# A change to a kernel

A Trainium2 kernel in raw Bass. Each change is traced through the code before it is run; then its result is given, and at the end why.

## The inputs

From the reference program:

~~~python
kernel_name = 'mk_hybrid_d2_jaxref_r8_12bae8'
~~~

The reference program's inputs, by name, type and shape:

~~~text
L0_attn_a_x: float32 [2, 512, 512]
L0_attn_a_w_q: float32 [512, 512]
L0_attn_a_w_k: float32 [512, 512]
L0_attn_a_w_v: float32 [512, 512]
L0_attn_a_w_o: float32 [512, 512]
L0_attn_b_W_in: float32 [2048, 512]
L0_attn_b_conv_w: float32 [1024, 4]
L0_attn_b_conv_b: float32 [1024]
L0_attn_b_W_x: float32 [64, 1024]
L0_attn_b_W_dt: float32 [1024, 32]
L0_attn_b_b_dt: float32 [1024]
L0_attn_b_A_log: float32 [1024, 16]
L0_attn_b_D: float32 [1024]
L0_attn_b_W_out: float32 [512, 1024]
L0_ffn_w_gate: float32 [1376, 512]
L0_ffn_b_gate: float32 [1376]
L0_ffn_w_up: float32 [1376, 512]
L0_ffn_b_up: float32 [1376]
L0_ffn_w_down: float32 [512, 1376]
L0_ffn_b_down: float32 [512]
L1_attn_a_wq: float32 [4096, 512]
L1_attn_a_wk: float32 [1024, 512]
L1_attn_a_wv: float32 [1024, 512]
L1_attn_a_wo: float32 [512, 4096]
L1_attn_b_w_gate: float32 [1376, 512]
L1_attn_b_w_up: float32 [1376, 512]
L1_attn_b_w_down: float32 [512, 1376]
L1_ffn_route_w: float32 [8, 512]
L1_ffn_A: float32 [8, 16, 512]
L1_ffn_Bw: float32 [8, 512, 16]
~~~

## The kernel

This version passes the check below. Parts that the changes do not touch are left out, as marked.

~~~python
from contextlib import ExitStack
import numpy as np
import concourse.bass as bass
from concourse import mybir
F32 = mybir.dt.float32
F32R = mybir.dt.float32r
I32 = mybir.dt.int32
BF16 = mybir.dt.bfloat16
ALU = mybir.AluOpType
ACT = mybir.ActivationFunctionType
AX = mybir.AxisListType
P = 128
B, L, H = 2, 512, 512
TT, HC = L // P, H // P
INTER = 1376
FK = -(-INTER // P)
D_IN, N_ST, R_DT, K_CONV = 1024, 16, 32, 4
DT = D_IN // P
A_HEADS, A_DK = 32, 16
G_KV, G_REP, G_HD = 8, 4, 128
GH = G_KV * G_REP
SYS, IMG = 35, 107
E, R_LORA = 8, 16
EW = E * R_LORA + E
A_QUADS = A_HEADS // 4
A_ROWS = 3 * A_DK
A_LAG = 6
A_VW = 32
BITS = 5
ARENA = 19300
TOPK = INTER // 2
TK_W = [512, 512, INTER - 1024]
LN_EPS, RMS_EPS = 1e-5, 1e-6
RING, RING_IN = 8, 4
HL = L // 2
QS = 8
NG = 4
SEG = HL + 1
G_RING = 3
def unit_names():
    names = [("aq", m) for m in range(HC)] + [("ak", m) for m in range(HC)]
    names += [("av", c) for c in range(HC)] + [("ao", c) for c in range(HC)]
    names += [(w, k) for k in range(FK) for w in ("fg", "fu", "fd")]
    names += [(w, i) for i in range(DT) for w in ("mx", "mg", "mo")]
    names += [("gv", i) for i in range(2 * HC)] + [("gk", g) for g in range(G_KV)]
    names += [(w, h) for h in range(G_KV * G_REP) for w in ("gq", "go")]
    names += [(w, j, c) for j in range(len(TK_W)) for w in ("tg", "tu") for c in range(HC)]
    names += [("td", k) for k in range(FK)]
    return names
UNIT_AT = {n: i for i, n in enumerate(unit_names())}
def schedule():
    s = []
    def ffn(b):
        s = []
        for k in range(FK + 1):
            s += [("fproj", b, k), ("fmul", b, k)] if k < FK else []
            s += [("fdown", b, k - 1)] if k else []
        return s
    def scan(b):
        return [("scan", b, half, i, q) for half in range(2) for i in range(DT) for q in range(N_ST // QS)]
    def back(b):
        return [("mback", b, i) for i in range(DT + 1)]
    def front(b):
        return [("mproj", b), ("mssm", b), ("mturn", b)]
    def mix(a, c):
        out, done = [], 0
        for n, item in enumerate(a):
            out.append(item)
            want = (n + 1) * len(c) // len(a)
            out += c[done:want]
            done = want
        return out
# ... lines 73 to 112 left out
def scan_group(b, half, i, g):
    return ((2 * b + half) * DT + i) * (N_ST // NG) + g
def columns(widths):
    at, out = 0, {}
    for name, w in widths:
        out[name] = (at, at + w)
        at += w
    return out, at
CONST, CONST_W = columns([("ident", P), ("mask", P), ("key_scale", P), ("cos", L), ("sin", L), ("rev", E)])
SMALL, SMALL_W = columns([("b_gate", FK), ("b_up", FK), ("conv_w", DT * K_CONV), ("conv_b", DT), ("b_dt", DT), ("D", DT),
                          ("A_log", DT * N_ST), ("W_x", DT * 64), ("W_dt", D_IN), ("route_A", HC * (E * R_LORA + E)), ("Bw", H)])
SEMS = """const_in small_in bdown_in x_in_0 x_in_1 x_out unit_in_0 unit_in_1 unit_in_2 unit_in_3
unit_hi unit_split unit_used consts_ready eps_set negA_exp dve_step act_step x_added
ln_stat ln_sqrt ln_rows ln_turned ln_hi ln_lo
a_proj a_hi a_lo a_stack_out_0 a_stack_out_1 a_stack_in_0 a_stack_in_1 a_stack_in_2 a_v a_v_kept a_ones a_kept_ones
a_scores a_max a_max_split a_max_turned a_max_rows a_max_in_0 a_max_in_1 a_ones_in a_scores_T a_exp a_values a_quad_kept a_quad_turned a_normed o_turned o_hi o_lo a_out
f_gate f_up f_gated f_mul f_split f_acc
m_proj m_pad_zero m_pad m_conv m_silu m_ssm m_ssm_kept m_rms_in m_rms_sqrt m_rows m_turned m_rows_kept m_bc_out m_bc_in_0 m_bc_in_1
m_dt_pre m_dt_exp m_dt_ln m_dt_clip m_dt_sub m_dtx m_dA m_u m_h m_hc m_y m_y_kept
g_v g_v_kept g_k g_q g_swap g_cos g_rot g_roped g_q_high g_k_split g_q_split g_scores g_shift g_exp g_p g_turned g_pT_act g_pT_dve
g_values g_hi g_lo g_out
l_h l_read l_wh l_turned l_kept l_out
k_bits k_cand k_count k_mask k_gate k_up k_silu k_up_kept k_abs k_masked k_turned k_hi k_lo k_acc
""".split()
def added_by_row(items):
    per = dict(attn_out=TT, gqa=TT * G_KV, lora=TT, topk=TT)
    total, done = 0, {}
    for it in items:
        n = per.get(it[0], 0)
        if it[0] == "fdown" and it[2] == FK - 1 or it[0] == "mback" and it[2] == DT:
            n = TT
        total += n
        done[it[1]] = total if n else done.get(it[1], 0)
    return done
def hybrid_layers(nc, x_d, units_d, const_d, small_d, bdown_d, out_d):
# ... lines 148 to 152 left out
    for it in items:
        first_unit.append(n)
        n += len(item_units(it))
    with ExitStack() as ctx:
        def sb(name, shape, dt=F32):
            return ctx.enter_context(nc.sbuf_tensor(name, shape, dt))
        s = {n: ctx.enter_context(nc.semaphore(n)) for n in SEMS}
# ... lines 160 to 183 left out
        f_g = sb("f_g", [P, 512])
        f_s = sb("f_s", [P, 512])
        f_hi = sb("f_hi", [P, 2, 512], F32R)
        f_lo = sb("f_lo", [P, 2, 512], F32R)
# ... lines 188 to 190 left out
        def cut(stage, words, parts=1, dt=F32):
            at = cuts.get(stage, 0)
            cuts[stage] = at + words
            base, size = areas["rows" if stage in ("n", "l", "m_rows") else "stages"]
            assert cuts[stage] <= size, (stage, cuts[stage])
            t = nc.alloc_sbuf_tensor_at(f"{stage}_{at}", [P, words * 4 // mybir.dt.size(dt)], dt, offset=base + 4 * at, align_bytes=4)
            return t[:, :] if parts == 1 else t[:, :].rearrange("p (a c) -> p a c", a=parts)
# ... lines 198 to 213 left out
        m_e, m_l, m_dt = cut("m_rows", 2 * HL, 2), cut("m_rows", 2 * HL, 2), cut("m_rows", 4 * HL, 4)
        m_v, m_dtx = cut("m", 2 * HL, 2), cut("m", 2 * HL, 2)
        m_dA, m_st = cut("m", 2 * NG * SEG, 2 * NG), cut("m", G_RING * NG * SEG, G_RING * NG)
# ... lines 217 to 249 left out
        ps = ctx.enter_context(nc.psum_tensor("ps", [P, 8, 512], F32))
        def col(name, lo=0, hi=None):
            a, b = (CONST if name in CONST else SMALL)[name]
            t = const if name in CONST else small
            return t[:, a + lo:(a + hi if hi is not None else b)]
        def across(ap, n):
            return ap.unsqueeze(ap.ndim).broadcast_to(list(ap.shape) + [n])
        ident = col("ident")
        stack_d = nc.dram_tensor("stack_scratch", (B, 2, 3, A_HEADS, A_DK, L), F32, kind="Internal").ap()
        bc_d = nc.dram_tensor("bc_scratch", (B, 2 * N_ST, L), F32, kind="Internal").ap()
        def counting(eng, step=None):
            made, seen, uses = {}, {}, {}
            def did(ins, sem=None):
                sem = step if sem is None else sem
                ins.then_inc(sem, 1)
                made[sem.name] = made.get(sem.name, 0) + 1
                eng.wait_ge(sem, made[sem.name])
            def go(ins, sem=None):
                sem = step if sem is None else sem
                ins.then_inc(sem, 1)
                made[sem.name] = made.get(sem.name, 0) + 1
            def own(sem, back):
                if made.get(sem.name, 0) > back:
                    eng.wait_ge(sem, made[sem.name] - back)
            def need(sem, k=1):
                seen[sem.name] = seen.get(sem.name, 0) + k
                eng.wait_ge(sem, seen[sem.name])
            def reuse(name, sem, depth=1, step=1):
                uses[name] = uses.get(name, 0) + 1
                if uses[name] > depth:
                    eng.wait_ge(sem, step * (uses[name] - depth))
            def f_reuse():
                uses["f"] = uses.get("f", 0) + 1
                if uses["f"] > 2:
                    eng.wait_ge(s["unit_used"], down_units[uses["f"] - 3] + 1)
            def skip_f():
                uses["f"] = uses.get("f", 0) + 1
# ... lines 287 to 294 left out
            def load_units(upto):
                while at["u"] < min(upto, len(order)):
                    u = at["u"]
                    if u >= RING_IN:
                        sp.wait_ge(s["unit_split"], u - RING_IN + 1)
                    sp.dma_start(w_in[:, u % RING_IN], units_d[UNIT_AT[order[u]]]).then_inc(unit_in[u % RING_IN], 16)
                    at["u"] += 1
            def load_bc(b, half, q):
                for r in (q * QS, q * QS + 4, N_ST + q * QS, N_ST + q * QS + 4):
                    sp.dma_start(m_bc[:, r:r + 4], bc_d[b, r:r + 4, half * HL:(half + 1) * HL].partition_broadcast(P))\
                        .then_inc(bc_in[q], 16)
# ... lines 306 to 319 left out
                                c["need"](sem)
# ... lines 321 to 327 left out
                    def load_quad(j):
                        if j > 2:
                            sp.wait_ge(s["a_scores_T"], 4 * A_HEADS * b + 16 * (j - 2))
                        for qk, dst in ((0, a_q), (1, a_k)):
                            for h in range(4):
                                row = h % 2 * 64
                                sp.dma_start(dst[row:row + A_ROWS, j % 3 * 2 + h // 2].bitcast(F32), stack_d[b, qk, :, 4 * j + h])\
                                    .then_inc(stack_in[j % 3], 16)
# ... lines 336 to 374 left out
            def split_units(upto):
                while at["u"] < min(upto, len(order)):
                    u = at["u"]
                    raw, r = w_in[:, u % RING_IN], u % RING
                    pool.wait_ge(unit_in[u % RING_IN], 16 * (u // RING_IN + 1))
                    if u >= RING:
                        pool.wait_ge(s["unit_used"], u - RING + 1)
                    c["did"](nc.gpsimd.tensor_scalar(w_hi[:, r], raw, 1.0, 1.0, ALU.mult, ALU.mult), s["unit_hi"])
                    c["did"](nc.gpsimd.tensor_tensor(w_lo[:, r], raw, w_hi[:, r].bitcast(F32), ALU.subtract), s["unit_split"])
                    at["u"] += 1
# ... lines 385 to 389 left out
                        c["did"](nc.gpsimd.tensor_tensor(k_s[:, t], k_u[:, t], k_abs[:, t], ALU.mult), s["k_masked"])
# ... lines 391 to 399 left out
                        c["did"](nc.gpsimd.tensor_tensor(sw, sw, col("sin"), ALU.mult), s["g_rot"])
# ... lines 401 to 404 left out
                            c["did"](nc.gpsimd.tensor_tensor(g_q_lo[:, r], g_qk[:, r], g_q_hi[:, r].bitcast(F32), ALU.subtract), s["g_q_split"])
# ... lines 406 to 410 left out
        def _(pe):
            c = counting(pe)
            need = c["need"]
            T = nc.tensor
            drains, drained = {}, {}
            at = {"u": 0, "owed": 0, "stacks": [0, 0, 0], "maxima": [0, 0], "ones": 0}
            def claim(bank, sem):
                if bank in drained:
                    pe.wait_ge(*drained[bank])
                drains[sem.name] = drains.get(sem.name, 0) + 1
                drained[bank] = (sem, drains[sem.name])
                return ps[:, bank]
            def mm(out, lhsT, rhs, start, stop, sem=None):
                ins = T.matmul(out, lhsT, rhs, start=start, stop=stop)
                if sem is not None:
                    ins.then_inc(sem, 1)
                elif at["owed"]:
                    ins.then_inc(s["unit_used"], at["owed"])
                    at["owed"] = 0
            def mm3(out, lhi, llo, rhi, rlo, start, stop, sem=None):
                mm(out, llo, rhi, start, False)
                mm(out, lhi, rlo, False, False)
                mm(out, lhi, rhi, False, stop, sem)
            def turn(out, in_, sem=None):
                ins = T.transpose(out, in_, ident)
                if sem is not None:
                    ins.then_inc(sem, 1)
            def unit(name, ahead=0):
                u = at["u"] + ahead
                assert order[u] == name, (order[u], name)
                pe.wait_ge(s["unit_split"], u + 1)
                return w_hi[:, u % RING], w_lo[:, u % RING]
            def release(k=1):
                at["u"] += k
                at["owed"] += k
            def project(bank_ap, name, b, sem):
                hi, lo = unit(name)
                for k in range(HC):
                    w = slice(k * P, (k + 1) * P)
                    mm3(bank_ap, hi[:, w], lo[:, w], hT_hi[:, b, k], hT_lo[:, b, k], k == 0, k == HC - 1,
                        sem if k == HC - 1 else None)
                release()
            def rows(bank_ap, names, src_hi, src_lo, t, width, sem):
                for k in range(HC):
                    hi, lo = unit(names[k], k)
                    w = slice(t * P, (t + 1) * P)
                    mm3(bank_ap[:, 0:width], src_hi[:, k, w], src_lo[:, k, w], hi[:, 0:width], lo[:, 0:width],
                        k == 0, k == HC - 1, sem if k == HC - 1 else None)
            def turn_tiles(src, turned, drain):
                for k in range(HC):
                    o = claim(k, drain)
                    for t in range(TT):
                        turn(o[:, t * P:(t + 1) * P], src[:, t, k * P:(k + 1) * P], turned if t == TT - 1 else None)
            def ln(b):
                need(s["ln_rows"], TT)
                turn_tiles(xn, s["ln_turned"], s["ln_lo"])
                need(s["ln_lo"], HC)
            def attn_qkv(b):
                for w in ("aq", "ak"):
                    for m in range(HC):
                        project(claim(4 + m % 2, s["a_lo"]), (w, m), b, s["a_proj"])
                for t in range(TT):
                    rows(claim(t, s["a_v_kept"]), [("av", k) for k in range(HC)], hT_hi[:, b], hT_lo[:, b], t, H, s["a_v"])
                release(HC)
                need(s["a_v_kept"], TT)
            def attn_heads(b):
                if b == 0:
                    need(s["a_kept_ones"], 2 * TT)
                def maxima(k):
                    j, bank = k // TT - 1, 6 + (k // TT - 1) % 2
                    if k % TT == 0 and 0 <= j < A_QUADS:
                        need(s["a_max_split"])
                        turn(claim(bank, s["a_max_rows"])[0:32, 0:P], a_max_hl[:, j % 2].bitcast(F32), s["a_max_turned"])
                for k in range(TT * A_QUADS + A_LAG + 3):
# ... lines 485 to 524 left out
                    if kQ >= 0 and kQ % TT == 0:
                        o = claim(6 + kQ // TT % 2, s["a_normed"])
                        for t in range(TT):
                            turn(o[:, t * P:(t + 1) * P], a_quad[:, t * P:(t + 1) * P], s["a_quad_turned"] if t == TT - 1 else None)
            def attn_out(b):
                need(s["a_normed"], A_HEADS // 4)
                turn_tiles(a_o, s["o_turned"], s["o_lo"])
                need(s["o_lo"], HC)
                for t in range(TT):
                    rows(claim(4 + t % 2, s["x_added"]), [("ao", k) for k in range(HC)], a_oT_hi, a_oT_lo, t, H, s["a_out"])
                release(HC)
            def down(name, k, last, split, acc, kp=P):
                need(split)
                hi, lo = unit(name)
                for t in range(TT):
                    if k == 0:
                        claim(t, s["x_added"])
                    w = slice(t * P, (t + 1) * P)
                    mm3(ps[:, t], f_hi[0:kp, k % 2, w], f_lo[0:kp, k % 2, w], hi[0:kp], lo[0:kp], k == 0, k == last,
                        acc if k == last else None)
                release()
            def fproj(b, k):
                project(claim(4, s["f_gated"]), ("fg", k), b, s["f_gate"])
                project(claim(5, s["f_mul"]), ("fu", k), b, s["f_up"])
            def fdown(b, k):
                down(("fd", k), k, FK - 1, s["f_split"], s["f_acc"])
            def mproj(b):
                for i in range(DT):
                    project(claim(4 + i % 2, s["m_pad"]), ("mx", i), b, s["m_proj"])
            def mssm(b):
                need(s["m_silu"], DT)
                claim(6, s["m_ssm_kept"])
                for t in range(TT):
                    for i in range(DT):
                        mm(ps[:, 6, t * 64:(t + 1) * 64], m_xs[:, i, t * P:(t + 1) * P], col("W_x", i * 64, (i + 1) * 64),
                           i == 0, i == DT - 1, s["m_ssm"] if (t, i) == (TT - 1, DT - 1) else None)
            def mturn(b):
                need(s["m_rows"])
                o = claim(7, s["m_rows_kept"])
                for t in range(TT):
                    turn(o[0:64, t * P:(t + 1) * P], m_ssm[:, t], s["m_turned"] if t == TT - 1 else None)
            def scan_first(b):
                need(s["m_rows_kept"])
            def scan(b, half, i, q):
                def time_steps(i):
                    o = claim(6, s["m_dt_clip"])
                    for r in range(2):
                        mm(o[:, r * HL:(r + 1) * HL], col("W_dt", (i + r) * P, (i + r + 1) * P)[0:R_DT],
                           m_ssmT[0:R_DT, half * HL:(half + 1) * HL], True, True, s["m_dt_pre"] if r else None)
                if (half, i, q) == (0, 0, 0):
                    scan_first(b)
                if (i, q) == (0, 0):
                    time_steps(0)
                if q == 0:
                    if i % 2 and i + 1 < DT:
                        time_steps(i + 1)
                    claim(7, s["m_y_kept"])
                for g in range(q * QS // NG, (q + 1) * QS // NG):
                    need(s["m_hc"])
                    slot = scan_group(b, half, i, g) % G_RING * NG
                    for r in range(NG):
                        st = g * NG + r
                        mm(ps[:, 7, 0:HL], ident, m_st[:, slot + r, 1:SEG], st == 0, st == N_ST - 1, s["m_y"] if r == NG - 1 else None)
            def mback(b, i):
                if i < DT:
                    project(claim(4 + i % 2, s["f_gated"]), ("mg", i), b, s["f_gate"])
                    drains[s["f_mul"].name] += 1
                if i:
                    down(("mo", i - 1), i - 1, DT - 1, s["f_split"], s["f_acc"])
# ... lines 594 to 598 left out
                def claim_rope(bank):
                    o = claim(bank, s["g_swap"])
                    drains["g_swap"] += 1
                    drained[bank] = (s["g_swap"], drains["g_swap"])
                    return o
# ... lines 604 to 627 left out
                def turns(h, t):
                    need(s["g_p"])
                    o = claim(4 + t % 2, s["g_pT_act"] if t else s["g_pT_dve"])
                    for kt in range(t + 1):
                        turn(o[:, kt * P:(kt + 1) * P], g_p[t][:, kt * P:(kt + 1) * P], s["g_turned"] if kt == t else None)
                def values(h):
                    need(s["g_pT_act"], TT - 1)
                    need(s["g_pT_dve"])
                    o = claim(6, s["g_lo"])
                    for kt in range(TT):
                        mm(o[:, kt * P:], g_v[:, kt, h // G_REP * P:(h // G_REP + 1) * P], g_pT[:, kt, kt * P:],
                           kt == 0, kt == TT - 1, s["g_values"] if kt == TT - 1 else None)
                def out_rows(g, tiles):
                    if 0 in tiles:
                        need(s["g_lo"], G_REP)
                    for t in tiles:
                        o = claim(g_out_bank[t], s["x_added"])
                        for r in range(G_REP):
                            hi, lo = unit(("go", g * G_REP + r), r)
                            w = slice(t * P, (t + 1) * P)
                            mm3(o, g_a_hi[:, r, w], g_a_lo[:, r, w], hi, lo, r == 0, r == G_REP - 1,
                                s["g_out"] if r == G_REP - 1 else None)
                    if TT - 1 in tiles:
                        release(G_REP)
# ... lines 652 to 701 left out
            for n, it in enumerate(items):
                if n == 1:
                    pe.wait_ge(s["small_in"], 16)
                    pe.wait_ge(s["consts_ready"], 1)
                if it[0] in stages:
                    stages[it[0]](*it[1:])
        @block.scalar
        def _(act):
            c = counting(act, s["act_step"])
            did, go, need, reuse = c["did"], c["go"], c["need"], c["reuse"]
            A = nc.scalar.activation
            heads_done = {"g": 0, "swap": 0, "counts": 0}
            def ln(b):
                need(s["ln_stat"])
                did(A(sd[:, :], mv[:, :, 1], ACT.Sqrt, bias=eps[:, 0:1]), s["ln_sqrt"])
                for k in range(HC):
                    need(s["ln_turned"])
                    did(A(hT_hi[:, b, k], ps[:, k], ACT.Copy), s["ln_hi"])
            def attn_qkv(b):
                for m in range(2 * HC):
                    need(s["a_proj"])
                    reuse(f"a_hi{m % 2}", stack_out[m % 2], 1, 3 * 16)
                    did(A(a_hi[:, m % 2], ps[:, 4 + m % 2], ACT.Copy), s["a_hi"])
                for t in range(TT):
                    need(s["a_v"])
                    did(A(a_v[:, t].rearrange("p (h d) -> p h d", h=A_HEADS)[:, :, 0:A_DK], ps[:, t].rearrange("p (h d) -> p h d", h=A_HEADS), ACT.Copy),
                        s["a_v_kept"])
            def attn_heads(b):
                def maxima(k):
                    j, bank = k // TT - 1, 6 + (k // TT - 1) % 2
                    if k % TT == 0 and 0 <= j < A_QUADS:
                        need(s["a_max_turned"])
                        reuse(f"max_in{j % 2}", max_in[j % 2], 1, 2 * 16)
                        go(A(a_max_T[0:32, j % 2], ps[0:32, bank, 0:P], ACT.Copy), s["a_max_rows"])
                for k in range(TT * A_QUADS + A_LAG + 3):
                    kQ = k - A_LAG - 5
                    if kQ >= 0 and kQ % TT == 0:
                        quad = kQ // TT
                        act.wait_ge(s["a_values"], TT * (A_QUADS * b + quad + 1))
                        reuse("a_quad", s["a_quad_turned"])
                        go(A(a_quad, ps[:, 6 + quad % 2], ACT.Copy), s["a_quad_kept"])
                    kT = k - A_LAG
                    for pair in range(2):
                        if 0 <= kT < TT * A_QUADS:
                            if kT > 1 or b:
                                act.wait_ge(s["a_values"], TT * A_QUADS * b + max(kT - 1, 0))
                            for h in range(2):
                                need(s["a_scores_T"])
                                go(A(a_pT[:, kT % 2 * 4 + pair * 2 + h], ps[:, 4 + h], ACT.Exp, scale=A_DK ** -0.5), s["a_exp"])
                        if pair == 0:
                            maxima(k)
            def attn_out(b):
                for k in range(HC):
                    need(s["o_turned"])
                    did(A(a_oT_hi[:, k], ps[:, k], ACT.Copy), s["o_hi"])
            def fmul(b, k):
                need(s["f_gate"])
                reuse("f_g", s["f_mul"])
                did(A(f_g[:, :], ps[:, 4], ACT.Silu, bias=col("b_gate", k, k + 1)), s["f_gated"])
            def mproj(b):
                need(s["m_pad_zero"])
                for i in range(DT + 1):
                    if i < DT:
                        need(s["m_proj"])
                        reuse("m_pad", s["m_conv"], 2)
                        did(A(m_pad[:, i % 2, K_CONV - 1:K_CONV - 1 + L], ps[:, 4 + i % 2], ACT.Copy), s["m_pad"])
                    if i:
                        need(s["m_conv"])
                        did(A(m_xs[:, i - 1], m_acc[:, (i - 1) % 2], ACT.Silu), s["m_silu"])
            def mssm(b):
                need(s["m_rms_in"])
                did(A(m_rms, m_rms, ACT.Sqrt, bias=eps[:, 1:2]), s["m_rms_sqrt"])
            def mturn(b):
                need(s["m_turned"])
                did(A(m_ssmT[0:64, :], ps[0:64, 7], ACT.Copy), s["m_rows_kept"])
            def scan(b, half, i, q):
                def time_steps(i):
                    need(s["m_dt_pre"])
                    reuse("m_e", s["m_dt_sub"])
                    for r in range(2):
                        did(A(m_e[:, r], ps[:, 6, r * HL:(r + 1) * HL], ACT.Abs, bias=col("b_dt", i + r, i + r + 1)))
                    did(A(m_e, m_e, ACT.Exp, scale=-1.0), s["m_dt_exp"])
                    did(A(m_l, m_e, ACT.Ln, bias=1.0), s["m_dt_ln"])
                if (i, q) == (0, 0):
                    time_steps(0)
                if q == 0 and i % 2 == 0:
                    need(s["m_dtx"])
                for g in range(q * QS // NG, (q + 1) * QS // NG):
                    n = scan_group(b, half, i, g)
                    if n >= 2:
                        act.wait_ge(s["m_h"], n - 1)
                    for r in range(NG):
                        st = i * N_ST + g * NG + r
                        go(A(m_dA[:, n % 2 * NG + r, 1:SEG], m_dt[:, i % 4], ACT.Exp, scale=negA[:, st:st + 1]), s["m_dA"])
                if q == 0 and i % 2 and i + 1 < DT:
                    time_steps(i + 1)
            def mback(b, i):
                if i < DT:
                    need(s["f_gate"])
                    reuse("f_g", s["f_mul"])
                    did(A(f_g[:, :], ps[:, 4 + i % 2], ACT.Silu), s["f_gated"])
            def gqa(b):
                for half in range(2):
                    for t in range(TT):
                        need(s["g_v"])
                        did(A(g_v[:, t, half * 512:(half + 1) * 512], ps[:, t], ACT.Copy), s["g_v_kept"])
                def swap(bank):
                    need(s["g_cos"])
                    reuse("g_sw", s["g_roped"], 2)
                    sw = g_sw[:, heads_done["swap"] % 2]
                    heads_done["swap"] += 1
                    did(A(sw[0:64, :], ps[64:128, bank], ACT.Copy), s["g_swap"])
                    did(A(sw[64:128, :], ps[0:64, bank], ACT.Copy), s["g_swap"])
                def exp(t):
                    bank, at_s = g_bank[t]
                    if t % 2 == 0:
                        need(s["g_shift"])
                    if heads_done["g"]:
                        act.wait_ge(s["g_turned"], heads_done["g"] * TT)
                    did(A(g_p[t], g_s0 if t == 0 else ps[:, bank, at_s:at_s + (t + 1) * P], ACT.Exp, bias=g_sh[:, t:t + 1],
                          scale=G_HD ** -0.5, accum_out=g_sum[:, t:t + 1]), s["g_exp"])
                def keep_turned(t):
                    act.wait_ge(s["g_turned"], heads_done["g"] * TT + t + 1)
                    if heads_done["g"]:
                        act.wait_ge(s["g_values"], heads_done["g"])
                    did(A(g_pT[:, 0:t + 1, t * P:(t + 1) * P], ps[:, 4 + t % 2, 0:(t + 1) * P].rearrange("p (a c) -> p a c", c=P),
                          ACT.Copy), s["g_pT_act"])
                def keep_values(h):
                    need(s["g_values"])
                    if h % G_REP == 0:
                        reuse("g_a_hi", s["g_out"], 1, TT)
                    did(A(g_a_hi[:, h % G_REP], ps[:, 6], ACT.Copy), s["g_hi"])
                swap(3)
                swap(7)
                swap(7)
                for h in range(GH):
                    exp(0)
                    exp(1)
                    late = h % G_REP == 1 and h > 1
                    if h and not late:
                        keep_values(h - 1)
                    exp(2)
                    exp(3)
                    if late:
                        keep_values(h - 1)
                    keep_turned(1)
                    keep_turned(2)
                    if h + 2 < GH:
                        swap(7)
                    if (h + 3) % G_REP == 0 and h + 3 < GH:
                        swap(3)
                    keep_turned(3)
                    heads_done["g"] += 1
                keep_values(GH - 1)
            def lora(b):
                need(s["l_turned"])
                did(A(l_whT, ps[:, 6], ACT.Copy), s["l_kept"])
            def topk(b):
# ... lines 860 to 867 left out
                def one_bit(counts, cands):
                    act.wait_ge(s["k_cand"], cands + 1)
                    for r in range(2):
                        A(k_sign[:, r * INTER:(r + 1) * INTER], k_abs[:, 2 + r], ACT.Sign, bias=k_cand.bitcast(F32)[:, 2 + r:3 + r], scale=-1.0,
                          accum_out=k_sum[:, r:r + 1]).then_inc(s["k_count"], 1)
                    act.wait_ge(s["k_count"], counts + 2)
                one_bit(first, first // 2)
                with act.Fori(0, 30 // BITS) as r:
                    for j in range(BITS):
                        one_bit(r * (2 * BITS) + (first + 2 + 2 * j), r * BITS + (first // 2 + 1 + j))
                heads_done["counts"] += 62
                for k in range(FK):
                    kp = min(P, INTER - k * P)
                    need(s["k_turned"])
                    c["f_reuse"]()
                    did(A(f_hi[0:kp, k % 2], ps[0:kp, 4 + k % 2], ACT.Copy), s["k_hi"])
            stages = dict(ln=ln, attn_qkv=attn_qkv, attn_heads=attn_heads, attn_out=attn_out, fmul=fmul, mproj=mproj, mssm=mssm, mturn=mturn,
                          scan=scan, mback=mback, gqa=gqa, lora=lora, topk=topk)
            act.wait_ge(s["eps_set"], 2)
            for n, it in enumerate(items):
                if n == 1:
                    act.wait_ge(s["small_in"], 16)
                    did(A(negA[:, :], col("A_log"), ACT.Exp), s["negA_exp"])
                    act.wait_ge(s["consts_ready"], 1)
                if it[0] == "fmul" or it[0] == "mback" and it[2] < DT:
                    c["skip_f"]()
                if it[0] in stages:
                    stages[it[0]](*it[1:])
        @block.vector
        def _(dve):
            c = counting(dve, s["dve_step"])
            did, go, need, reuse = c["did"], c["go"], c["need"], c["reuse"]
            V = nc.vector
            done = {"g": 0, "bits": 0, "cands": 0, "swap": 0}
            own, held = c["own"], []
            def split(hi, lo, src, sem):
                did(V.tensor_copy(hi, src))
                did(V.tensor_tensor(lo, src, hi.bitcast(F32), ALU.subtract), sem)
            def add_rows(b, t, bank):
                go(V.tensor_tensor(x[:, b, t], x[:, b, t], ps[:, bank], ALU.add), s["x_added"])
            def ln(b):
                own(s["x_added"], 0)
                for t in range(TT):
                    go(V.bn_stats(stat[:, t], x[:, b, t]))
                own(s["dve_step"], 0)
                for t in range(TT - 1):
                    go(V.bn_aggr(mv[:, t], stat[:, t]))
                did(V.bn_aggr(mv[:, TT - 1], stat[:, TT - 1]), s["ln_stat"])
                need(s["ln_sqrt"])
                did(V.reciprocal(sd[:, :], sd[:, :]))
                for t in range(TT):
                    go(V.tensor_scalar(xn[:, t], x[:, b, t], mv[:, t, 0:1], sd[:, t:t + 1], ALU.subtract, ALU.mult), s["ln_rows"])
                for k in range(HC):
                    need(s["ln_hi"])
                    go(V.tensor_tensor(hT_lo[:, b, k], ps[:, k], hT_hi[:, b, k].bitcast(F32), ALU.subtract), s["ln_lo"])
            def attn_qkv(b):
                if b == 0:
                    heads = a_v.rearrange("p t (h d) -> p t h d", h=A_HEADS)
                    for t in range(TT):
                        go(V.memset(heads[:, t, :, A_DK:A_DK + 1], 1.0), s["a_kept_ones"])
                        go(V.memset(heads[:, t, :, A_DK + 1:A_VW], 0.0), s["a_kept_ones"])
                for m in range(2 * HC):
                    need(s["a_hi"])
                    reuse(f"a_lo{m % 2}", stack_out[m % 2], 1, 3 * 16)
                    did(V.tensor_tensor(a_lo[:, m % 2], ps[:, 4 + m % 2], a_hi[:, m % 2].bitcast(F32), ALU.subtract), s["a_lo"])
            def norm(quad):
                need(s["a_quad_turned"])
                o = ps[:, 6 + quad % 2].rearrange("p (t h d) -> p t h d", t=TT, h=4)
                did(V.reciprocal(a_inv.rearrange("p (t h) -> p t h", t=TT), o[:, :, :, A_DK]))
                did(V.tensor_tensor(a_o[:, :, 64 * quad:64 * quad + 64].rearrange("p t (h d) -> p t h d", h=4), o[:, :, :, 0:A_DK],
                                    across(a_inv.rearrange("p (t h) -> p t h", t=TT), A_DK), ALU.mult), s["a_normed"])
            def attn_heads(b):
                go(V.memset(a_quad, 1.0), s["a_ones"])
                for k in range(TT * A_QUADS + A_LAG + 3):
# ... lines 942 to 945 left out
                    if j < A_QUADS:
# ... lines 947 to 952 left out
                        if r == TT - 1:
# ... lines 954 to 958 left out
                            go(V.scalar_tensor_tensor(hl[:, :, 1], top, -1.0, hl[:, :, 0].bitcast(F32), ALU.mult, ALU.subtract), s["a_max_split"])
            def attn_out(b):
                for k in range(HC):
                    need(s["o_hi"])
                    did(V.tensor_tensor(a_oT_lo[:, k], ps[:, k], a_oT_hi[:, k].bitcast(F32), ALU.subtract), s["o_lo"])
                for t in range(TT):
                    need(s["a_out"])
                    add_rows(b, t, 4 + t % 2)
            def add_accumulators(b, acc):
                for t in range(TT):
                    need(acc)
                    add_rows(b, t, t)
            def fmul(b, k):
                if k == 0:
                    for t in range(TT):
                        did(V.tensor_tensor(x[:, b, t], x[:, b, t], bdown[:, :], ALU.add))
                need(s["f_gated"])
                need(s["f_up"])
                did(V.scalar_tensor_tensor(f_s[:, :], ps[:, 5], col("b_up", k, k + 1), f_g[:, :], ALU.add, ALU.mult), s["f_mul"])
                c["f_reuse"]()
                split(f_hi[:, k % 2], f_lo[:, k % 2], f_s[:, :], s["f_split"])
            def fdown(b, k):
                if k == FK - 1:
                    add_accumulators(b, s["f_acc"])
            def mproj(b):
                did(V.memset(m_pad[:, :, 0:K_CONV - 1], 0.0), s["m_pad_zero"])
                for i in range(DT):
                    need(s["m_pad"])
                    if i >= 2:
                        dve.wait_ge(s["m_silu"], b * DT + i - 1)
                    acc = m_acc[:, i % 2]
                    w = [col("conv_w", i * K_CONV + j, i * K_CONV + j + 1) for j in range(K_CONV)]
                    did(V.tensor_scalar(acc, m_pad[:, i % 2, 0:L], w[0], col("conv_b", i, i + 1), ALU.mult, ALU.add))
                    for j in range(1, K_CONV):
                        did(V.scalar_tensor_tensor(acc, m_pad[:, i % 2, j:j + L], w[j], acc, ALU.mult, ALU.add),
                            s["m_conv"] if j == K_CONV - 1 else None)
            def mssm(b):
                need(s["m_ssm"])
                did(V.tensor_copy(m_ssm, ps[:, 6, 0:TT * 64].rearrange("p (t f) -> p t f", t=TT)), s["m_ssm_kept"])
# ... lines 998 to 1003 left out
                need(s["m_rms_sqrt"])
                did(V.reciprocal(m_rms, m_rms))
                for k, (lo, hi) in enumerate(parts):
                    did(V.tensor_tensor(m_ssm[:, :, lo:hi], m_ssm[:, :, lo:hi], across(m_rms[:, k * TT:(k + 1) * TT], hi - lo),
                                        ALU.mult), s["m_rows"] if k == 2 else None)
            def scan(b, half, i, q):
                tokens = slice(half * HL, (half + 1) * HL)
                def time_steps_1(i):
                    need(s["m_dt_exp"])
                    for r in range(2):
                        go(V.tensor_scalar(m_dt[:, i % 4 + r], ps[:, 6, r * HL:(r + 1) * HL], col("b_dt", i + r, i + r + 1), 0.0,
                                           ALU.add, ALU.max), s["m_dt_clip"] if r else None)
                    did(V.tensor_scalar(m_v, m_e, 1.0, 1.0, ALU.add, ALU.subtract))
                    did(V.tensor_tensor(m_v, m_v, m_e, ALU.subtract))
                def time_steps_2(i):
                    dt = m_dt[:, i % 4:i % 4 + 2]
                    need(s["m_dt_ln"])
                    did(V.tensor_tensor(m_v, m_l, m_v, ALU.subtract), s["m_dt_sub"])
                    did(V.tensor_tensor(dt, dt, m_v, ALU.add))
                    did(V.tensor_tensor(m_dtx, dt, m_xs[:, i:i + 2, tokens], ALU.mult), s["m_dtx"])
                def skip():
                    pi, ptokens = held.pop()
                    y = m_xs[:, pi, ptokens]
                    need(s["m_y"], N_ST // NG)
                    did(V.scalar_tensor_tensor(y, y, col("D", pi, pi + 1), ps[:, 7, 0:HL], ALU.mult, ALU.add), s["m_y_kept"])
                def inputs(half, i, g):
                    n = scan_group(b, half, i, g)
                    slot = n % G_RING * NG
                    if n >= G_RING:
                        dve.wait_ge(s["m_y"], n - G_RING + 1)
                    if i == 0:
                        dve.wait_ge(bc_in[g * NG // QS], 16 * 4 * (2 * b + half + 1))
                    if half:
                        at = i * N_ST + g * NG
                        go(V.tensor_copy(m_st[:, slot:slot + NG, 0:1], m_last[:, at:at + NG].unsqueeze(2)))
                    go(V.tensor_tensor(m_st[:, slot:slot + NG, 1:SEG], m_dtx[:, i % 2].unsqueeze(1).broadcast_to([P, NG, HL]),
                                       m_bc[:, g * NG:(g + 1) * NG], ALU.mult), s["m_u"])
                def following(g):
                    at = (half * DT + i) * (N_ST // NG) + g + 1
                    return at // (DT * N_ST // NG), at // (N_ST // NG) % DT, at % (N_ST // NG)
# ... lines 1044 to 1050 left out
                for g in range(q * QS // NG, (q + 1) * QS // NG):
# ... lines 1052 to 1054 left out
                    if q == 1 and i % 2 and i + 1 < DT:
                        if g == QS // NG:
                            time_steps_1(i + 1)
                        else:
                            time_steps_2(i + 1)
                    dve.wait_ge(s["m_dA"], NG * (n + 1))
                    own(s["dve_step"], 0)
                    states = m_st[:, slot:slot + NG].rearrange("p a t -> p (a t)")
# ... lines 1063 to 1076 left out
                if q == N_ST // QS - 1:
                    held.append((i, tokens))
                    if (half, i) == (1, DT - 1):
                        skip()
            def mback(b, i):
                if i < DT:
                    need(s["f_gated"])
                    did(V.tensor_tensor(f_s[:, :], m_xs[:, i], f_g[:, :], ALU.mult), s["f_mul"])
                    c["f_reuse"]()
                    split(f_hi[:, i % 2], f_lo[:, i % 2], f_s[:, :], s["f_split"])
                else:
                    add_accumulators(b, s["f_acc"])
            def gqa(b):
                def times_cos(out, bank, sem):
                    need(sem)
                    did(V.tensor_tensor(out, ps[:, bank], col("cos"), ALU.mult), s["g_cos"])
                def rope(out, part):
                    need(s["g_rot"])
                    did(V.tensor_tensor(out, part, g_sw[:, done["swap"] % 2], ALU.add), s["g_roped"])
                    done["swap"] += 1
                def rope_k(g):
                    rope(g_kk, g_kc)
                    k0, g = g_kk[:, 0:P], g % 2
                    did(V.tensor_copy(g_k0_hi[:, g], k0))
                    did(V.tensor_tensor(g_k0_lo[:, g], k0, g_k0_hi[:, g].bitcast(F32), ALU.subtract))
                    go(V.tensor_scalar(g_kk[:, 0:SYS], g_kk[:, 0:SYS], 0.5, None, ALU.mult))
                    did(V.tensor_scalar(g_kk[:, SYS:IMG], g_kk[:, SYS:IMG], 1.5, None, ALU.mult))
                    split(g_k_hi[:, g], g_k_lo[:, g], g_kk, s["g_k_split"])
                def rope_q(h):
                    reuse("g_qk", s["g_q_split"], 2)
                    rope(g_qk[:, h % 2], g_qc)
                    did(V.tensor_copy(g_q_hi[:, h % 2], g_qk[:, h % 2]), s["g_q_high"])
                def top(t, src=None):
                    bank, at_s = g_bank[t]
                    return V.reduce_max(g_max[:, t:t + 1], ps[:, bank, at_s:at_s + (t + 1) * P] if src is None else src, AX.X)
                def shifts(t):
                    pair = slice(t, t + 2)
                    did(V.tensor_scalar(g_sh[:, pair], g_max[:, pair], -G_HD ** -0.5, None, ALU.mult), s["g_shift"])
                def norms(t):
                    need(s["g_exp"], 2)
                    did(V.reciprocal(g_inv[:, t:t + 2], g_sum[:, t:t + 2]))
                    go(V.tensor_scalar(g_p[t], g_p[t], g_inv[:, t:t + 1], None, ALU.mult), s["g_p"])
                    go(V.tensor_scalar(g_p[t + 1], g_p[t + 1], g_inv[:, t + 1:t + 2], None, ALU.mult), s["g_p"])
                def keep_turned(t):
                    dve.wait_ge(s["g_turned"], done["g"] * TT + t + 1)
                    if done["g"]:
                        dve.wait_ge(s["g_values"], done["g"])
                    did(V.tensor_copy(g_pT[:, 0:t + 1, t * P:(t + 1) * P],
                                      ps[:, 4 + t % 2, 0:(t + 1) * P].rearrange("p (a c) -> p a c", c=P)), s["g_pT_dve"])
                def values_low(h):
                    need(s["g_hi"])
                    did(V.tensor_tensor(g_a_lo[:, h % G_REP], ps[:, 6], g_a_hi[:, h % G_REP].bitcast(F32), ALU.subtract), s["g_lo"])
                def add(t):
                    need(s["g_out"])
                    add_rows(b, t, g_out_bank[t])
# ... lines 1132 to 1190 left out
            def topk(b):
# ... lines 1192 to 1217 left out
                def next_bits(shift, steps):
                    V.tensor_scalar(k_bit, k_bit, shift, None, ALU.logical_shift_right).then_inc(s["k_bits"], 1)
                    dve.wait_ge(s["k_bits"], steps + 1)
# ... lines 1221 to 1242 left out
                for t in range(TT):
                    th = thr[:, t:t + 1]
                    did(V.tensor_scalar(k_junk[:, 0], k_abs[:, t], th, None, ALU.is_lt, ALU.add, accum_out=k_cnt[:, t:t + 1]))
                    did(V.tensor_scalar(k_drop[:, t:t + 1], k_cnt[:, t:t + 1], -1.0, TOPK + 0.5, ALU.mult, ALU.add))
                    did(V.tensor_scalar(k_eq, k_abs[:, t], th, None, ALU.is_equal))
                    did(V.tensor_tensor_scan(k_s[:, t], k_eq, k_eq, 0.0, ALU.add, ALU.max))
                    did(V.scalar_tensor_tensor(k_eq, k_s[:, t], k_drop[:, t:t + 1], k_eq, ALU.is_gt, ALU.mult))
                    did(V.scalar_tensor_tensor(k_abs[:, t], k_abs[:, t], th, k_eq, ALU.is_gt, ALU.add), s["k_mask"])
                for k in range(FK):
                    kp = min(P, INTER - k * P)
                    need(s["k_hi"])
                    c["f_reuse"]()
                    go(V.tensor_tensor(f_lo[0:kp, k % 2], ps[0:kp, 4 + k % 2], f_hi[0:kp, k % 2].bitcast(F32), ALU.subtract), s["k_lo"])
                add_accumulators(b, s["k_acc"])
            stages = dict(ln=ln, attn_qkv=attn_qkv, attn_heads=attn_heads, attn_out=attn_out, fmul=fmul, fdown=fdown, mproj=mproj, mssm=mssm,
                          scan=scan, mback=mback, gqa=gqa, lora=lora, topk=topk)
            did(V.memset(eps[:, 0:1], LN_EPS), s["eps_set"])
            did(V.memset(eps[:, 1:2], RMS_EPS), s["eps_set"])
            dve.wait_ge(x_in[0], 16)
            for n, it in enumerate(items):
                if n == 1:
                    dve.wait_ge(s["const_in"], 16)
                    dve.wait_ge(s["small_in"], 16)
                    dve.wait_ge(s["bdown_in"], 16)
                    dve.wait_ge(x_in[1], 16)
                    did(V.tensor_copy(ident_r[:, :], ident))
                    did(V.tensor_copy(mask_r[:, :], col("mask")))
                    split(ra_hi[:, :], ra_lo[:, :], col("route_A"), None)
                    dve.wait_ge(s["negA_exp"], 1)
# ... lines 1272 to 1275 left out
    def out_tile(m, rows):
        part = np.zeros((P, H), np.float32)
        part[:rows.shape[0]] = rows
        return part.T.reshape(HC, P, P).transpose(1, 0, 2).reshape(P, HC * P)
    def in_rows(cols):
        part = np.zeros((P, 512), np.float32)
        part[:cols.shape[1], :cols.shape[0]] = cols.T
        return part
# ... lines 1284 to 1303 left out
    def put(name, v):
        c[:, slice(*CONST[name])] = v
# ... lines 1306 to 1318 left out
    def put(name, v):
        a, b = SMALL[name]
        c[:v.shape[0], a:b] = v.reshape(v.shape[0], -1)
    def by_tile(v, n):
        pad = np.zeros((n * P,) + v.shape[1:], np.float32)
        pad[:v.shape[0]] = v
        return pad.reshape((n, P) + v.shape[1:]).swapaxes(0, 1)
    put("b_gate", by_tile(w["L0_ffn_b_gate"], FK))
    put("b_up", by_tile(w["L0_ffn_b_up"], FK))
    put("conv_w", by_tile(w["L0_attn_b_conv_w"], DT))
    put("conv_b", by_tile(w["L0_attn_b_conv_b"], DT))
    put("b_dt", by_tile(w["L0_attn_b_b_dt"], DT))
# ... lines 1331 to 1338 left out
def kernel(**inputs):
# ... lines 1340 to 1350 left out
    args = [nc.dram_tensor(n, a.shape, mybir.dt.from_np(a.dtype), kind="ExternalInput").ap() for n, a in arrays.items()]
    out = nc.dram_tensor("out", (B, L, H), F32, kind="ExternalOutput").ap()
# ... lines 1353 to 1356 left out
~~~

## The check

Each version is built for the chip and then run in the instruction-level simulator with its race detector on. The run must end, and the outputs must be finite and agree with the reference within bounds. A version can fail by a data race, a semaphore race, a deadlock, NaN or inf, wrong values, a read of memory that it has not written, or a refusal by the build. The simulator fills memory that was never written with NaN and refuses most reads of bytes that still belong to an earlier tile.

## Change 1, to the kernel above

~~~diff
--- before.py
+++ after.py
@@ -55,6 +55,7 @@
         for k in range(FK + 1):
             s += [("fproj", b, k), ("fmul", b, k)] if k < FK else []
             s += [("fdown", b, k - 1)] if k else []
+            s += [("fsplit", b, k)] if k < FK else []
         return s
     def scan(b):
         return [("scan", b, half, i, q) for half in range(2) for i in range(DT) for q in range(N_ST // QS)]
@@ -126,7 +127,7 @@
 ln_stat ln_sqrt ln_rows ln_turned ln_hi ln_lo
 a_proj a_hi a_lo a_stack_out_0 a_stack_out_1 a_stack_in_0 a_stack_in_1 a_stack_in_2 a_v a_v_kept a_ones a_kept_ones
 a_scores a_max a_max_split a_max_turned a_max_rows a_max_in_0 a_max_in_1 a_ones_in a_scores_T a_exp a_values a_quad_kept a_quad_turned a_normed o_turned o_hi o_lo a_out
-f_gate f_up f_gated f_mul f_split f_acc
+f_gate f_up f_gated f_mul f_high f_split f_acc
 m_proj m_pad_zero m_pad m_conv m_silu m_ssm m_ssm_kept m_rms_in m_rms_sqrt m_rows m_turned m_rows_kept m_bc_out m_bc_in_0 m_bc_in_1
 m_dt_pre m_dt_exp m_dt_ln m_dt_clip m_dt_sub m_dtx m_dA m_u m_h m_hc m_y m_y_kept
 g_v g_v_kept g_k g_q g_swap g_cos g_rot g_roped g_q_high g_k_split g_q_split g_scores g_shift g_exp g_p g_turned g_pT_act g_pT_dve
@@ -568,6 +569,8 @@
             def scan(b, half, i, q):
                 def time_steps(i):
                     o = claim(6, s["m_dt_clip"])
+                    drains["m_dt_clip"] += 1
+                    drained[6] = (s["m_dt_clip"], drains["m_dt_clip"])
                     for r in range(2):
                         mm(o[:, r * HL:(r + 1) * HL], col("W_dt", (i + r) * P, (i + r + 1) * P)[0:R_DT],
                            m_ssmT[0:R_DT, half * HL:(half + 1) * HL], True, True, s["m_dt_pre"] if r else None)
@@ -711,6 +714,7 @@
             did, go, need, reuse = c["did"], c["go"], c["need"], c["reuse"]
             A = nc.scalar.activation
             heads_done = {"g": 0, "swap": 0, "counts": 0}
+            uses = {"mul": 0}
             def ln(b):
                 need(s["ln_stat"])
                 did(A(sd[:, :], mv[:, :, 1], ACT.Sqrt, bias=eps[:, 0:1]), s["ln_sqrt"])
@@ -758,6 +762,11 @@
                 need(s["f_gate"])
                 reuse("f_g", s["f_mul"])
                 did(A(f_g[:, :], ps[:, 4], ACT.Silu, bias=col("b_gate", k, k + 1)), s["f_gated"])
+                uses["mul"] += 1
+            def fsplit(b, k):
+                act.wait_ge(s["f_mul"], uses["mul"])
+                c["f_reuse"]()
+                go(A(f_hi[:, k % 2], f_s[:, :], ACT.Copy), s["f_high"])
             def mproj(b):
                 need(s["m_pad_zero"])
                 for i in range(DT + 1):
@@ -782,6 +791,9 @@
                         did(A(m_e[:, r], ps[:, 6, r * HL:(r + 1) * HL], ACT.Abs, bias=col("b_dt", i + r, i + r + 1)))
                     did(A(m_e, m_e, ACT.Exp, scale=-1.0), s["m_dt_exp"])
                     did(A(m_l, m_e, ACT.Ln, bias=1.0), s["m_dt_ln"])
+                    c["own"](s["m_dA"], 0)
+                    for r in range(2):
+                        go(A(m_dt[:, i % 4 + r], ps[:, 6, r * HL:(r + 1) * HL], ACT.Relu, bias=col("b_dt", i + r, i + r + 1)), s["m_dt_clip"])
                 if (i, q) == (0, 0):
                     time_steps(0)
                 if q == 0 and i % 2 == 0:
@@ -800,6 +812,7 @@
                     need(s["f_gate"])
                     reuse("f_g", s["f_mul"])
                     did(A(f_g[:, :], ps[:, 4 + i % 2], ACT.Silu), s["f_gated"])
+                    uses["mul"] += 1
             def gqa(b):
                 for half in range(2):
                     for t in range(TT):
@@ -881,7 +894,7 @@
                     need(s["k_turned"])
                     c["f_reuse"]()
                     did(A(f_hi[0:kp, k % 2], ps[0:kp, 4 + k % 2], ACT.Copy), s["k_hi"])
-            stages = dict(ln=ln, attn_qkv=attn_qkv, attn_heads=attn_heads, attn_out=attn_out, fmul=fmul, mproj=mproj, mssm=mssm, mturn=mturn,
+            stages = dict(ln=ln, attn_qkv=attn_qkv, attn_heads=attn_heads, attn_out=attn_out, fmul=fmul, fsplit=fsplit, mproj=mproj, mssm=mssm, mturn=mturn,
                           scan=scan, mback=mback, gqa=gqa, lora=lora, topk=topk)
             act.wait_ge(s["eps_set"], 2)
             for n, it in enumerate(items):
@@ -889,7 +902,7 @@
                     act.wait_ge(s["small_in"], 16)
                     did(A(negA[:, :], col("A_log"), ACT.Exp), s["negA_exp"])
                     act.wait_ge(s["consts_ready"], 1)
-                if it[0] == "fmul" or it[0] == "mback" and it[2] < DT:
+                if it[0] == "mback" and it[2] < DT:
                     c["skip_f"]()
                 if it[0] in stages:
                     stages[it[0]](*it[1:])
@@ -974,9 +987,13 @@
                         did(V.tensor_tensor(x[:, b, t], x[:, b, t], bdown[:, :], ALU.add))
                 need(s["f_gated"])
                 need(s["f_up"])
-                did(V.scalar_tensor_tensor(f_s[:, :], ps[:, 5], col("b_up", k, k + 1), f_g[:, :], ALU.add, ALU.mult), s["f_mul"])
+                own(s["f_split"], 0)
+                go(V.scalar_tensor_tensor(f_s[:, :], ps[:, 5], col("b_up", k, k + 1), f_g[:, :], ALU.add, ALU.mult), s["f_mul"])
+            def fsplit(b, k):
+                own(s["f_mul"], 0)
+                need(s["f_high"])
                 c["f_reuse"]()
-                split(f_hi[:, k % 2], f_lo[:, k % 2], f_s[:, :], s["f_split"])
+                go(V.tensor_tensor(f_lo[:, k % 2], f_s[:, :], f_hi[:, k % 2].bitcast(F32), ALU.subtract), s["f_split"])
             def fdown(b, k):
                 if k == FK - 1:
                     add_accumulators(b, s["f_acc"])
@@ -1010,15 +1027,13 @@
                 tokens = slice(half * HL, (half + 1) * HL)
                 def time_steps_1(i):
                     need(s["m_dt_exp"])
-                    for r in range(2):
-                        go(V.tensor_scalar(m_dt[:, i % 4 + r], ps[:, 6, r * HL:(r + 1) * HL], col("b_dt", i + r, i + r + 1), 0.0,
-                                           ALU.add, ALU.max), s["m_dt_clip"] if r else None)
                     did(V.tensor_scalar(m_v, m_e, 1.0, 1.0, ALU.add, ALU.subtract))
                     did(V.tensor_tensor(m_v, m_v, m_e, ALU.subtract))
                 def time_steps_2(i):
                     dt = m_dt[:, i % 4:i % 4 + 2]
                     need(s["m_dt_ln"])
                     did(V.tensor_tensor(m_v, m_l, m_v, ALU.subtract), s["m_dt_sub"])
+                    need(s["m_dt_clip"], 2)
                     did(V.tensor_tensor(dt, dt, m_v, ALU.add))
                     did(V.tensor_tensor(m_dtx, dt, m_xs[:, i:i + 2, tokens], ALU.mult), s["m_dtx"])
                 def skip():
@@ -1254,7 +1269,7 @@
                     c["f_reuse"]()
                     go(V.tensor_tensor(f_lo[0:kp, k % 2], ps[0:kp, 4 + k % 2], f_hi[0:kp, k % 2].bitcast(F32), ALU.subtract), s["k_lo"])
                 add_accumulators(b, s["k_acc"])
-            stages = dict(ln=ln, attn_qkv=attn_qkv, attn_heads=attn_heads, attn_out=attn_out, fmul=fmul, fdown=fdown, mproj=mproj, mssm=mssm,
+            stages = dict(ln=ln, attn_qkv=attn_qkv, attn_heads=attn_heads, attn_out=attn_out, fmul=fmul, fsplit=fsplit, fdown=fdown, mproj=mproj, mssm=mssm,
                           scan=scan, mback=mback, gqa=gqa, lora=lora, topk=topk)
             did(V.memset(eps[:, 0:1], LN_EPS), s["eps_set"])
             did(V.memset(eps[:, 1:2], RMS_EPS), s["eps_set"])
~~~

### Trace

1. The hunks, in order.
- `ffn`: adds `("fsplit", b, k)` after `("fdown", b, k - 1)` for k < FK = 11.
- `SEMS`: adds `f_high`.
- PE `scan.time_steps`: raises `drains["m_dt_clip"]` again and rewrites `drained[6]`.
- ACT: a `uses = {"mul": 0}` counter, raised in `fmul` and `mback`; a new `fsplit` that writes `f_hi` from `f_s`; `time_steps` gains a wait on own `m_dA` and two `Relu` writes of `m_dt` from bank 6; `skip_f` is kept for `mback` only; the stage dict gains `fsplit`.
- DVE: `fmul` writes `f_s` with `go`; `fsplit` writes `f_lo`; the clip leaves `time_steps_1`; `need(s["m_dt_clip"], 2)` enters `time_steps_2`; the stage dict gains `fsplit`.

2. Item order. Each round gives fproj k, fmul k, fdown k-1, fsplit k. For k = 0 it is fproj 0, fmul 0, fsplit 0; for k = 11 only fdown 10. PE, which has no such stage, skips it through `if it[0] in stages`. The body of `item_units` is left out, as are `schedule` and the building of `down_units`. `fmul`, which draws no units on PE, already passes through the same list. Nothing printed ties a position to the old item count.

3. Semaphore `f_mul`. ACT waits `act.wait_ge(s["f_mul"], uses["mul"])`. Does the count match? DVE adds one per `fmul` and one per `mback` with i < DT. ACT's counter rises in exactly those places. After fmul 0 the wait is 1, after fmul 10 it is 11; eight mback rounds make 19 on both sides. On PE, `claim(5, s["f_mul"])` counts fproj and `drains[s["f_mul"].name] += 1` counts mback, so those agree too. The name `uses` inside `counting` is a separate closure dictionary.

4. `f_s`. Its writer in fmul k is `go`, so when do readers run? DVE's reader first runs `own(s["f_mul"], 0)`; ACT's reader waits on `f_mul`. The next write is in fmul k+1, after `own(s["f_split"], 0)`. That covers the DVE read. The ACT read is finished because DVE had passed `need(s["f_high"])` before issuing `f_lo`. An mback writes `f_s` without `own`: does a pending `f_lo` read race? The ffn ends with `add_accumulators(b, s["f_acc"])`, and PE reached `f_acc` only after `need(split)` on `f_split`, so the read had completed.

5. `f_hi` slots, k % 2. ACT calls `f_reuse` once per fsplit, where it used to call `skip_f` once per fmul, so use counts stay aligned with DVE. For k = 2 it waits on `down_units` two uses back, fdown 0. That down read both f_hi and f_lo after `f_split`, hence ACT's previous write and DVE's read of that slot are past.
The odd length matters: k = 10 uses slot 0 and the next phase begins at slot 0, while `f_reuse` looks only two uses back. Does ACT overwrite slot 0 too early? ACT's fsplit 0 waits for the `f_mul` of the new phase's fmul 0, which DVE issues after the four `need(acc)` of the earlier phase. Those increments sit on the last matmul of each row tile, so fdown 10 is done. For mback, DVE writes `f_hi` itself after the same `f_acc` needs. No overlap.

6. `f_lo`. Its write follows DVE's own `f_reuse` and `need(s["f_high"])`, one per call. The operands are SBUF tensors; the ACT copy to an F32R tile matches the form of `hT_hi`. `f_split` sits on the subtraction, and that subtraction depends on `f_high`, so PE's wait orders both tiles.

7. Can the ffn deadlock? ACT fsplit k needs `unit_used` for fdown k-2. `release()` leaves it owed and the first matmul of a later `mm3` pays it; fproj k stands before fsplit k and pays. fproj k needs bank 4 (`f_gated` of k-1) and bank 5 (`f_mul` of k-1), both from earlier items. fdown k-1 needs `f_split` of k-1, also earlier. For fsplit 1 the unit is the previous phase's last down, paid at latest by fproj 0. Interposed scan items wait on earlier items as well, as far as printed.

8. The clip counts. PE's first `time_steps`: claim gives 1, the added line 2, `drained[6]` = (m_dt_clip, 2). The second: claim waits for 2, counter 3 then 4. ACT increments twice per `time_steps`: 2, 4, and so on. DVE's `need(..., 2)` waits 2, 4, once per pair. The only incrementer left is ACT, since the DVE clip is deleted, so no second source can satisfy the wait.

9. Bank 6. Readers are now Abs and Relu on ACT alone. Abs is `did`; both Relus are counted before PE writes the bank again. A later owner of bank 6 meets `drained[6]` with the full count. `skip` on DVE reads bank 7. Two engines in one bank would raise a collision per the Trainium skill's PSUM page, but the counted handover keeps PE out until both Relus finish.

10. `m_dt` write after read. ACT writes slots i%4 and i%4+1. For i = 4, slots 0 and 1 were read by ACT's `m_dA` exps for i = 0, 1; `c["own"](s["m_dA"], 0)` waits for every one issued. DVE read them in the `m_dtx` multiply of pair 0, and ACT passed `need(s["m_dtx"])` at i = 0. At the start of half 1, slots 0 and 1 last held pair 4; its `m_dtx` was awaited at i = 4. Middle trip i = 6 reuses slots 2 and 3 of pair 2: awaited at i = 2.

11. `m_dt` read after write. DVE's `dt + m_v` follows `need(s["m_dt_clip"], 2)`. ACT's exps for the pair follow `need(s["m_dtx"])` on even i. `Relu` of input plus `b_dt` equals the removed add and max with 0. The bias is a per-partition column, as in the Abs above it.

12. Removed wait in `time_steps_1`: its `go` for r = 0 raised `dve_step`, and the following `did` waited for it. That `did` still waits on the smaller count. `m_v` still comes after `need(s["m_dt_exp"])`, and `m_e` reuse still follows `m_dt_sub`. The call of both halves for i = 0 lies in omitted lines; the printed `i + 1` pair calls them once each.

13. Scan cycle? ACT's time_steps(i+1) comes at q = 0 after g 0 and 1; its own `m_dA` wait concerns exps already released. PE writes bank 6 earlier in the same item. DVE consumes at q = 1, g 2 and 3. Relu waits for nothing DVE does later, so the chain is acyclic.

14. `m_dt` lies in the "rows" area with ln's `xn`. ACT writes it only after `m_dt_pre`, whose matmul follows the transposes of `xn` on PE; matmuls complete in program order. `m_e` already lay in that area under ACT.

15. Forecast. No fault was found in the printed lines. The riskiest new access is ACT's write of `f_hi` slot 0 across a phase boundary, closed by `act.wait_ge(s["f_mul"], uses["mul"])` behind DVE's `need(acc)`. Next is the Relu into `m_dt`, closed by the own `m_dA` wait and `need(s["m_dtx"])`. The remaining risk is in the omitted schedule. The version should pass.

Verdict before the run: it passes the check (chance of passing: 86 in 100).

### Result

The version passed the check. It also gave the right result on a Trainium2 chip.

## Why change 1 passed

A near version deadlocked:

~~~text
DeadlockException: Deadlock detected!
simulate(): machine quiescent with 39 timeline(s) still parked — deadlock:
  Core 0: DVE waits for ACT, ACT waits for DVE.
  The program has branches, so an instruction said to be still to come may never run.
  Core 0: DVE is stuck at I-
~~~

From that version to this one:

~~~diff
--- before.py
+++ after.py
@@ -813,5 +813,5 @@
                     reuse("f_g", s["f_mul"])
                     did(A(f_g[:, :], ps[:, 4 + i % 2], ACT.Silu), s["f_gated"])
-                uses["mul"] += 1
+                    uses["mul"] += 1
             def gqa(b):
                 for half in range(2):
~~~

The easiest place to break is the new wait in ACT's `fsplit`, `act.wait_ge(s["f_mul"], uses["mul"])`. Its target is a hand-kept count, so it must equal what DVE has put on `f_mul`: one per `fmul` and one per `mback` with `i < DT`. In the passing version ACT raises `uses["mul"]` in `fmul` and under `if i < DT:` in `mback`, which gives 11 per ffn and 8 per mback on both sides.

The near version moves only that last increment out of the `if`. `mback` runs for `i` from 0 to `DT` = 8, so the counter gains 9 while DVE still adds 8. The first `fsplit` after a complete mback then waits for one `f_mul` more than exists. DVE has issued that round's `fmul` and sits in its own `fsplit` at `need(s["f_high"])`, which only ACT's copy raises. DVE reaches the next `fmul` only after that. The message names these two engines: "DVE waits for ACT, ACT waits for DVE". The pair of waits is likely, since the instruction id is cut off and `schedule` is left out. The rule comes from the code: a wait target must not exceed the increments that can come before it. The near version on a chip: not run.

The trace in hindsight. Step 3 decided it: it counted DVE's increments of `f_mul` against ACT's counter and found 11 after the last `fmul` and 19 with eight mback rounds. That equality is what the near version breaks. Step 15 named the `f_hi` slot across a phase boundary as the riskiest access, yet quoted the same wait as the line that closes it. Steps 2, 7, 12, 13 and 14 rested in part on left-out lines: `item_units`, the building of `down_units`, `schedule`, the first `time_steps_1` and `time_steps_2` calls, and the placing of `xn`. The simulator pass settles those doubts for the check; the reported chip run gave the right result as well.

To carry over. When a new wait uses a hand-kept count of another engine's increments, count both over every trip, including a loop's extra last trip such as `i == DT`, where the other engine adds nothing.
